# A change to a kernel

A Trainium2 kernel in raw Bass. Each change is traced through the code before it is run; then its result is given, and at the end why.

## The inputs

The reference program's inputs, by name, type and shape:

~~~text
L0_attn_hidden_states: float32 [1, 4096, 256]
L0_attn_position_embeddings: float32 [25, 256]
L0_attn_Wq: float32 [256, 256]
L0_attn_Wk: float32 [256, 256]
L0_attn_Wv: float32 [256, 256]
L0_attn_Wpost: float32 [256, 256]
L0_attn_Wrel: float32 [256, 256]
L0_attn_per_dim_scale: float32 [32]
L0_ffn_norm_weight: float32 [256]
L0_ffn_router_weight: float32 [8, 256]
L0_ffn_gate_up_weight: float32 [8, 1408, 256]
L0_ffn_down_weight: float32 [8, 256, 704]
L0_ffn_residual_alpha: float32 []
~~~

## The kernel

This version passes the check below. Parts that the changes do not touch are left out, as marked.

~~~python
from contextlib import ExitStack
import numpy as np
import concourse.bass as bass
from concourse import mybir
ALU = mybir.AluOpType
ACT = mybir.ActivationFunctionType
F32 = mybir.dt.float32
F32R = mybir.dt.float32r
I32 = mybir.dt.int32
AX_X = mybir.AxisListType.X
P = 128
T, D = 4096, 256
KD = D // P
H, DH = 8, 32
HM = 5
HC = P // DH
CHUNK, PAST = 12, 12
CTX = CHUNK + PAST
NPOS = CTX + 1
# ... lines 20 to 22 left out
LN_EPS, RMS_EPS = 1e-5, 1e-6
GB = 9
GQ = GB * CHUNK
GK = GQ + PAST
NWIN = 3
NG = -(-(-(-T // CHUNK)) // GB)
# ... lines 29 to 32 left out
HV = DH + 1
E, HID = 8, 704
TT = T // P
NB = (2 * T + E * (P - 1)) // P
NB_MIN = 2 * T // P
HALF = HID // 2
HCH = -(-HID // P)
HIDP = HCH * P
GU_COLS = KD * 2 * HID
WC = GU_COLS + HCH * D
NRING = 3
HI, LO = 0, 1
PASSES = ((HI, HI), (HI, LO), (LO, HI))
REST = HID - (HCH - 1) * P
NPC = 4
PC = WC // NPC
NST = 4
# ... lines 50 to 52 left out
PCS = 2 * NPC
# ... lines 54 to 57 left out
C_ID, C_TRI, C_ONE, C_IOTA = 0, P, 2 * P, 3 * P
# ... lines 59 to 65 left out
NC = C_OUT + GK
def constants():
# ... lines 68 to 74 left out
    before = blk[PAST:][None, :] - blk[:, None]
# ... lines 76 to 80 left out
    row = (blk + 1) * CHUNK + np.tile(np.arange(CHUNK), GB + 1)
# ... lines 82 to 84 left out
def program(nc, x, pos_t, wq, wk, wv, wpost, wrel, dim_scale, norm_w, router_t, w_raw, alpha, const_d,
            xn_d, nrm_d, bd_d, w_split, out):
    with ExitStack() as ctx:
# ... lines 88 to 94 left out
        def sem(name):
            return ctx.enter_context(nc.semaphore(name))
        psum = ctx.enter_context(nc.psum_tensor("psum", [P, 8, 512], F32))
        const = sb("const", [P, NC])
        att_w = sb("att_w", [P, 2, KD, D])
# ... lines 100 to 103 left out
        q_scale = sb("q_scale", [P, 8])
# ... lines 105 to 112 left out
        ident = const[:, C_ID:C_ID + P]
# ... lines 114 to 120 left out
        w_ring = sb("w_ring", [P, NRING, 2, WC], F32R)
        raw_at = cursor[0]
        raw = sb("raw", [P, NST, PC])
        vp_raw = sb("vp_raw", [P, 2, KD, D], at=raw_at)
        xn_all = sb("xn_all", [P, TT, D], at=ring_at)
        x_all = sb("x_all", [P, TT, D], at=ring_at + 2 * 2 * WC * 4)
        spare = sb("spare", [P, 15, D])
        def tile8(i):
            return spare[:, i, :].rearrange("p (t e) -> p t e", e=E)
# ... lines 130 to 137 left out
        win = at["win"].rearrange("p (b d) -> p b d", b=NWIN + 1)
# ... lines 139 to 142 left out
        v1 = at["v1"].rearrange("p (b h n) -> p b h n", b=5, h=H)
# ... lines 144 to 147 left out
        o_sb = at["o"].rearrange("p (h n) -> p h n", h=H)
# ... lines 149 to 160 left out
        small = sb("small", [P, 8, TT])
# ... lines 162 to 168 left out
        tab = spare[:, 13, 0:3 * NB].rearrange("p (a n) -> p a n", n=NB)
        rt_w = sb("rt_w", [P, 2, KD, E])
        nwp = sb("nwp", [P, KD])
# ... lines 172 to 178 stand in the diff
        s_const = sem("s_const")
        s_dim = sem("s_dim")
        s_small = sem("s_small")
        s_attw = sem("s_attw")
        s_vpw = sem("s_vpw")
# ... lines 184 to 188 left out
        s_raw = [sem(f"s_raw{i}") for i in range(NST)]
        s_hi = sem("s_hi")
        s_spl = sem("s_spl")
        s_wst = [sem(f"s_wst{i}") for i in range(PCS)]
        s_w = sem("s_w")
        s_st = sem("s_st")
        s_rt = sem("s_rt")
        s_sq = sem("s_sq")
        s_xn = sem("s_xn")
        s_nrm = sem("s_nrm")
        s_ra = sem("s_ra")
        s_xnst = [sem(f"s_xnst{i}") for i in range(5)]
        s_nrmst = sem("s_nrmst")
        s_nt = sem("s_nt")
        s_nte = sem("s_nte")
        s_lg = sem("s_lg")
# ... lines 205 to 209 left out
        s_rel = sem("s_rel")
        s_qs = sem("s_qs")
        s_ini = sem("s_ini")
# ... lines 213 to 218 stand in the diff
        s_te = sem("s_te")
        s_q = sem("s_q")
# ... lines 221 to 253 left out
        s_htb = sem("s_htb")
        s_htl = sem("s_htl")
# ... lines 256 to 267 stand in the diff
        NRT = 4
        def window(g):
            return g % NWIN if g < NG - 1 else NWIN
        def tokens(g):
            return min((g + 1) * GQ, T) - g * GQ
        def stores(g, b):
            return sum(i % 2 == b for i in range(g + 1))
        def piece(n):
            return E - 1 - n // NPC, slice(n % NPC * PC, (n % NPC + 1) * PC)
        def split_slot(e):
            return e if e < NRING else e % 2
# ... lines 279 to 294 stand in the diff
            elif NB_MIN <= b < NB:
                with eng.If(blocks > b):
                    work(b)
# ... lines 298 to 322 stand in the diff
                sp.dma_start(rows(xn_d, i), xn_all[:, first:last, :]).then_inc(s_xnst[i], 16)
            def rows_stored(done, g):
                for i, (first, last) in enumerate(PARTS):
                    if max(g * GQ - PAST, 0) < last * P and (g + 1) * GQ > first * P:
                        sp.wait_ge(done[i], 16)
            def store_normed(i):
                sp.wait_ge(s_nrm, (i + 1) * NRT)
                sp.dma_start(nrm_d[i * NRT * P:(i + 1) * NRT * P, :].rearrange("(t p) d -> p t d", p=P),
# ... lines 331 to 343 stand in the diff
                sp.dma_start(xw[PAST:PAST + tokens(g), g % NXW, :], x[g * GQ:g * GQ + tokens(g), :]).then_inc(
                    s_xr[g % NXW], 16)
            def flat_out(g):
                sp.wait_ge(s_bde, g + 1)
                sp.dma_start(bd_d[g], bd[0:GQ, g % 2, :, :].rearrange("q n h -> q (n h)")).then_inc(s_bdw[g % 2], 16)
            def shift_in(g):
# ... lines 350 to 359 left out
                sp.dma_start(dst[r:GQ, :], src[NODD:GB]).then_inc(s_band[b], 16)
            def load_raw(n):
                if n < NSPL:
                    e, cols = piece(n)
                    if n == 0:
                        sp.wait_ge(s_vpl, 1)
                    if n >= NST:
                        sp.wait_ge(s_spl, n - NST + 1)
                    sp.dma_start(raw[:, n % NST, :], w_raw[e, :, cols]).then_inc(s_raw[n % NST], 16)
            def load_expert(e, i):
                sp.wait_ge(s_w, 1 + 16 * ((e - NRING) * LPE + i))
# ... lines 371 to 379 stand in the diff
            for n in range(NST):
                load_raw(n)
            for s in range(NG + NSTEP):
                for n in pieces(s - 1):
                    load_raw(n + NST)
# ... lines 385 to 390 left out
                if 5 <= s:
                    g = s - 5
                    sp.wait_ge(s_r2, g + 1)
                    sp.dma_start(out[g * GQ:g * GQ + tokens(g), :], res[PAST:PAST + tokens(g), g % 2, :]).then_inc(
                        s_out[g % 2], 16)
# ... lines 396 to 405 stand in the diff
            for e in range(NRING, E):
                done = sp.value_load(first_blk[0:1, e - 2:e - 1], min_val=1, max_val=NB)
# ... lines 408 to 410 left out
            sp.wait_ge(s_w, 1 + 16 * (E - NRING) * LPE)
# ... lines 412 to 414 left out
        def _(pool):
            def normed(t):
                pool.wait_ge(s_xn, t + 1)
                pool.tensor_scalar(x_all[:, t, :], xn_all[:, t, :], s_tok[:, t:t + 1], None, ALU.mult).then_inc(s_nrm, 1)
            def add_x(g):
                pool.wait_ge(s_xr[g % NXW], 16 * (g // NXW + 1))
                pool.wait_ge(s_win[window(g)], 16 * windows(g))
                pool.tensor_tensor(xw[0:GK, g % NXW, :], xw[0:GK, g % NXW, :], win[0:GK, window(g), :],
                                   ALU.add).then_inc(s_xs, 1)
            def split(n):
                e, cols = piece(n)
                hi, lo = w_ring[:, split_slot(e), HI, cols], w_ring[:, split_slot(e), LO, cols]
                pool.wait_ge(s_hi, n + 1)
                pool.tensor_tensor(lo, raw[:, n % NST, :], hi.bitcast(F32), ALU.subtract).then_inc(s_spl, 1)
                if e >= NRING:
                    pool.wait_ge(s_spl, n + 1)
                    pool.dma_start(w_split[e, :, :, cols], w_ring[:, split_slot(e), :, cols].bitcast(F32)).then_inc(
                        s_wst[n % PCS], 16)
            def gather(b):
                if b >= NXG:
                    pool.wait_ge(s_xt, b - NXG + 1)
                pool.indirect_dma_start(
# ... lines 437 to 447 stand in the diff
                    pool.wait_ge(s_nrmst, 16 * (TT // NRT))
                    pool.wait_ge(s_rel, 1)
# ... lines 450 to 453 left out
                if 0 <= s - 3 < NG:
                    g = s - 3
                    pool.wait_ge(s_ex, g + 1)
# ... lines 457 to 463 stand in the diff
            def scatter(b):
                pool.wait_ge(s_y, b + 1)
                pool.wait_ge(s_sc, 16 * b)
                pool.indirect_dma_start(
                    out=out, out_offset=bass.IndirectOffsetOnAxis(ap=sca_i[:, b:b + 1], axis=0),
                    in_=y[:, b % 2, :], in_offset=None, bounds_check=T - 1, oob_is_err=False,
                    compute_op=ALU.add).then_inc(s_sc, 16)
# ... lines 471 to 481 left out
        def _(act):
            act.wait_ge(s_qs, 1)
# ... lines 484 to 503 stand in the diff
                    act.wait_ge(s_up, b - 1)
                loaded = act.value_load(blk_load[0:1, b:b + 1], min_val=1, max_val=1 + 16 * LPE * (E - NRING))
                act.wait_ge(s_w, loaded)
                for k in range(KD):
                    ins = act.activation(xT[:, b % 2, HI, k, :], psum[:, x_bank(b), k * P:(k + 1) * P], ACT.Copy,
                                         scale=nwp[:, k:k + 1])
                ins.then_inc(s_xte, 1)
            def evac_x(g):
# ... lines 512 to 516 left out
                act.activation(xnT[:, g % 2, :, :], turned, ACT.Copy).then_inc(s_te, 1)
            def repeat(g):
# ... lines 519 to 521 left out
                for a in range(2):
                    rel = shifted[0:GQ, g % 2, a, :, :].rearrange("p (r n) h -> p h r n", r=1)
                    ins = act.activation(spread[0:GQ, :, a, :, :],
                                         rel.to_broadcast([GQ, H, HK // CHUNK, CHUNK]), ACT.Copy)
                ins.then_inc(s_rep, 1)
# ... lines 527 to 534 stand in the diff
                    g = s - 3
                    act.wait_ge(s_s, g + 1)
                    sc = psum[0:GK, 0:HC, 0:KD * GQ]
                    act.activation(sc, sc, ACT.Tanh, scale=1.0 / SOFTCAP).then_inc(s_th, 1)
                    act.wait_ge(s_th, g + 1)
                    if g >= 2:
# ... lines 541 to 547 stand in the diff
                    act.wait_ge(s_v, s + 1)
                    if s == 0:
                        act.wait_ge(s_ini, 5)
                    if s >= 5:
# ... lines 552 to 568 stand in the diff
            def silu(b):
                act.wait_ge(s_gt, b + 1)
# ... lines 571 to 574 left out
            def round_h(b):
# ... lines 576 to 578 left out
                act.activation(hT[:, b % 2, HI, :, :].rearrange("p (a k) n -> p a (k n)", a=2),
                               psum[:, 4:6, 0:3 * P], ACT.Copy).then_inc(s_hta, 1)
# ... lines 581 to 586 left out
        def _(dve):
            chain = [0]
            def link(ins):
                chain[0] += 1
                ins.then_inc(s_rt, 1)
                dve.wait_ge(s_rt, chain[0])
# ... lines 593 to 602 stand in the diff
            dve.tensor_tensor(q_scale[:, 2:3], q_scale[:, 1:2], q_scale[:, 6:7], ALU.max).then_inc(s_qs, 1)
            dve.wait_ge(s_ea, 1)
            dve.tensor_scalar(q_scale[:, 4:5], q_scale[:, 3:4], 1.0, None, ALU.add).then_inc(s_qs, 1)
            dve.wait_ge(s_ea, 2)
            dve.wait_ge(s_qs, 2)
# ... lines 608 to 610 left out
            link(dve.reciprocal(q_scale[:, 6:7], q_scale[:, 6:7]))
            link(dve.scalar_tensor_tensor(out=q_scale[:, 6:7], in0=q_scale[:, 5:6], scalar=q_scale[:, 6:7],
                                          in1=q_scale[:, 7:8], op0=ALU.mult, op1=ALU.add))
            link(dve.tensor_tensor(q_scale[:, 6:7], q_scale[:, 6:7], q_scale[:, 3:4], ALU.mult))
            link(dve.scalar_tensor_tensor(out=q_scale[:, 6:7], in0=q_scale[:, 1:2], scalar=0.0,
# ... lines 616 to 622 stand in the diff
                            dve.wait_ge(s_x[n], 16)
                    ins = dve.bn_stats(st6[:, t, :], x_all[:, t, :])
                link(ins)
# ... lines 626 to 672 stand in the diff
                link(dve.tensor_reduce(small[:, 0, :], tile8(0), AX_X, ALU.max))
                dve.tensor_tensor(tile8(1), tile8(0), row(0, S8), ALU.subtract).then_inc(s_ra, 1)
                yield
                dve.wait_ge(s_ea, 3)
                link(dve.tensor_reduce(small[:, 1, :], tile8(2), AX_X, ALU.add))
# ... lines 678 to 696 stand in the diff
                link(dve.tensor_tensor(small[:, 2, :], small[:, 0, :], small[:, 1, :], ALU.add))
                link(dve.reciprocal(small[:, 2, :], small[:, 2, :]))
# ... lines 699 to 704 stand in the diff
                    ins = dve.tensor_tensor_scan(tile8(14)[:, :, e], ones[:, 0:TT], tile8(13)[:, :, e], 0.0,
                                                 ALU.mult, ALU.add)
                link(ins)
                yield
                link(dve.tensor_scalar(e8i[:, 0, :], tile8(14)[:, TT - 1, :], float(P - 1), float(P), ALU.add, ALU.max))
                link(dve.tensor_scalar(e8i[:, 1, :], e8i[:, 0, :], 7, 7, ALU.logical_shift_right, ALU.logical_shift_left))
                link(dve.tensor_copy(e8[:, 0, :], e8i[:, 1, :]))
# ... lines 712 to 717 stand in the diff
                dve.tensor_scalar(first_blk[:, :], e8i[0:1, 2, :], 7, None, ALU.logical_shift_right).then_inc(s_tab, 1)
                link(dve.tensor_tensor(tile8(14), tile8(14), tile8(13), ALU.subtract))
                link(dve.tensor_tensor(tile8(14), tile8(14),
                                       e8[:, 2, :].rearrange("p (a e) -> p a e", a=1).to_broadcast(S8), ALU.add))
                link(dve.tensor_tensor(tile8(14), psum[:, 4, 0:TT * E].rearrange("p (t e) -> p t e", e=E), tile8(14),
                                       ALU.add))
                for k in range(2):
                    yield
                    link(dve.tensor_tensor(tile8(8), tile8(14), tile8(10 + k), ALU.mult))
                    link(dve.tensor_reduce(small[:, 3, :], tile8(8), AX_X, ALU.add))
                    link(dve.tensor_copy(sl_i[:, 0, :], small[:, 3, :]))
                    link(dve.tensor_scalar(sl_i[:, 1, :], sl_i[:, 0, :], P - 1, None, ALU.bitwise_and))
                    link(dve.tensor_scalar(sl_i[:, 2, :], sl_i[:, 0, :], 7, 7, ALU.logical_shift_right,
# ... lines 731 to 736 stand in the diff
                                       e8[0:1, 1, :].rearrange("p (a e) -> p a e", a=1).to_broadcast([1, NB, E]),
                                       ALU.is_ge))
                link(dve.tensor_reduce(bef[:, 0, :], be[:, :, :], AX_X, ALU.add))
                link(dve.tensor_scalar(bef[:, 0, :], bef[:, 0, :], float(E - 1), None, ALU.min))
                link(dve.tensor_scalar(bef[:, 3, :], bef[:, 0, :], 1.0 - NRING, 0.0, ALU.add, ALU.max))
                dve.tensor_scalar(blk_load[:, :], bef[:, 3, :], 16.0 * LPE, 1.0, ALU.mult, ALU.add).then_inc(s_tab, 1)
# ... lines 743 to 745 left out
                dve.tensor_tensor(blk_slot[:, :], bef[:, 0, :], bef[:, 2, :], ALU.add).then_inc(s_w, 1)
# ... lines 747 to 750 left out
                for j in range(NBAT):
# ... lines 752 to 759 left out
                    dve.tensor_tensor(ohb[:, j % 2, :, 0, :], ohb[:, j % 2, :, 0, :],
                                      per(const[:, C_TOK + t:C_TOK + t + TB], NB), ALU.mult).then_inc(s_oh, 1)
                yield
                dve.wait_ge(s_inv, 2 * TT)
# ... lines 764 to 770 left out
                dve.tensor_scalar(sca_i[:, :], tab[:, 2, :], -1.0, None, ALU.add).then_inc(s_tab, 1)
                yield
            def hidden(b):
# ... lines 774 to 779 left out
                dve.tensor_tensor(hb[:, b % 2, HID:HIDP], psum[:, 3, HALF - REST:HALF], sg[:, b % 2, HID - REST:HID],
                                  ALU.mult).then_inc(s_h, 1)
            def rest_x(b):
                dve.wait_ge(s_xte, b + 1)
                for k in range(KD):
                    ins = dve.scalar_tensor_tensor(out=xT[:, b % 2, LO, k, :], in0=psum[:, x_bank(b), k * P:(k + 1) * P],
                                                   scalar=nwp[:, k:k + 1], in1=xT[:, b % 2, HI, k, :].bitcast(F32),
# ... lines 787 to 805 stand in the diff
                    dve.wait_ge(s_pv, g + 1)
                    pv = psum[0:GQ, 6, 0:H * HV].rearrange("p (h n) -> p h n", h=H)
                    dve.reciprocal(rden[0:GQ, :], pv[:, :, DH:HV].rearrange("p h n -> p (h n)")).then_inc(s_rc, 1)
# ... lines 809 to 811 left out
                    dve.tensor_tensor(o_sb[0:GQ, :, :], pv[:, :, 0:DH],
                                      rden[0:GQ, :].rearrange("p (h n) -> p h n", n=1).to_broadcast([GQ, H, DH]),
                                      ALU.mult).then_inc(s_o, 1)
                if 0 <= s - 3 < NG:
                    g = s - 3
                    dve.wait_ge(s_ex, g + 1)
                    dve.tensor_tensor(ex[0:GK, g % 2, HM:H, :], ex[0:GK, g % 2, HM:H, :],
                                      mask.rearrange("p (a n) -> p a n", a=1).to_broadcast([GK, H - HM, GQ]),
                                      ALU.mult).then_inc(s_mkd, 1)
                if 0 <= s - 5 < NG:
# ... lines 822 to 826 left out
                    dve.tensor_tensor(res[0:GK, g % 2, :], psum[0:GK, 7, 0:D], xw[0:GK, g % NXW, :],
                                      ALU.add).then_inc(s_r2, 1)
                if 0 <= s - 4 < NG:
# ... lines 830 to 835 left out
                    dve.wait_ge(s_oth, g + 1)
# ... lines 837 to 842 stand in the diff
                        dve.wait_ge(s_s, s - 3)
                    dve.tensor_scalar(kT[:, s % 4, :, :], psum[:, 1, 0:KD * GK].rearrange("p (k n) -> p k n", k=KD),
                                      float(K_SCALE), None, ALU.mult).then_inc(s_ke, 1)
                    dve.wait_ge(s_bd, s + 1)
                    if s >= 2:
                        dve.wait_ge(s_bdw[s % 2], 16 * (s // 2))
                    dve.tensor_copy(bd[0:GQ, s % 2, :, :],
                                    psum[0:GQ, 5, D:D + H * NPOS].rearrange("p (h n) -> p n h", h=H)).then_inc(s_bde, 1)
                if s == NG:
                    rest_x(0)
                if s == NG + 3:
                    hidden(0)
                    rest_x(1)
            def rest_h(b):
                dve.wait_ge(s_hta, b + 1)
                dve.tensor_tensor(hT[:, b % 2, LO, :, :].rearrange("p (a k) n -> p a (k n)", a=2), psum[:, 4:6, 0:3 * P],
                                  hT[:, b % 2, HI, :, :].bitcast(F32).rearrange("p (a k) n -> p a (k n)", a=2),
                                  ALU.subtract).then_inc(s_htl, 1)
# ... lines 861 to 863 left out
            def weigh(b):
# ... lines 865 to 867 left out
                dve.tensor_scalar(y[:, b % 2, :], psum[:, 6, 0:D], slot_w[:, b:b + 1], None, ALU.mult).then_inc(s_y, 1)
# ... lines 869 to 874 left out
        @block.tensor
# ... lines 876 to 900 stand in the diff
                mm(psum[:, 4, 0:TT * E], tri, hot, True, True).then_inc(s_cnt, 1)
                mm(psum[:, 4, TT * E:2 * TT * E], ones, hot, True, True).then_inc(s_cnt, 1)
            def tables(j):
                if 0 <= j < NBAT:
                    pe.wait_ge(s_oh, j + 1)
                    for n in range(TB):
                        mm(psum[:, 4, 0:2 * NB], oh[:, j % 2, n, :], ohb[:, j % 2, n, :, :].rearrange("p a n -> p (a n)"),
                           j == 0 and n == 0, j == NBAT - 1 and n == TB - 1).then_inc(s_inv, 1)
            def turn(g):
                pe.wait_ge(s_win[window(g)], 16 * windows(g))
                if g:
                    pe.wait_ge(s_te, g)
                    pe.wait_ge(s_xvl, g)
                if g >= 4:
                    pe.wait_ge(s_ex, g - 3)
                for k in range(KD):
                    ins = pe.matmul(psum[:, 2, k * GK:(k + 1) * GK], win[0:GK, window(g), k * P:(k + 1) * P], perm_in,
                                    start=True, stop=True, is_transpose=True)
                ins.then_inc(s_t, 1)
# ... lines 920 to 932 left out
            def gate_up(b):
                slots[b] = pe.value_load(blk_slot[0:1, b:b + 1], min_val=0, max_val=NRING - 1)
                pe.wait_ge(s_xtl, b + 1)
                for j in (0, 1, 2, 3) if b else (2, 3, 0, 1):
# ... lines 937 to 942 left out
                    for k in range(KD):
                        for px, pw in PASSES:
                            first = (k * 2 * HID) + j * HALF
# ... lines 946 to 962 left out
            def down(b):
# ... lines 964 to 968 left out
                for c in range(HCH):
                    for ph, pw in PASSES if c < HCH - 1 else PASSES[:2]:
                        first = GU_COLS + c * D
# ... lines 972 to 1052 left out
            def biases(s):
                pe.wait_ge(s_qe, s + 1)
                pe.wait_ge(s_ve, s + 1)
                for k in range(KD):
# ... lines 1057 to 1070 stand in the diff
                if s == S_HOT:
                    count()
# ... lines 1073 to 1096 stand in the diff
                    turn_x(0)
                if s == NG + 3:
# ... lines 1099 to 1112 left out
def kernel(**inputs):
# ... lines 1114 to 1135 left out
    args = [nc.dram_tensor("in_" + n, a.shape, mybir.dt.from_np(a.dtype), kind="ExternalInput").ap() for n, a in arrays.items()]
    args.append(nc.dram_tensor("xn_d", (T, D), F32, kind="Internal").ap())
    args.append(nc.dram_tensor("nrm_d", (T, D), F32, kind="Internal").ap())
    args.append(nc.dram_tensor("bd_d", (NG, GQ, NPOS * H), F32, kind="Internal").ap())
    args.append(nc.dram_tensor("w_split", (E, P, 2, WC), F32, kind="Internal").ap())
    args.append(nc.dram_tensor("out", (T, D), F32, kind="ExternalOutput").ap())
# ... lines 1142 to 1144 left out
~~~

## The check

Each version is built for the chip and then run in the instruction-level simulator with its race detector on. The run must end, and the outputs must be finite and agree with the reference within bounds. A version can fail by a data race, a semaphore race, a deadlock, NaN or inf, wrong values, a read of memory that it has not written, or a refusal by the build. The simulator fills memory that was never written with NaN and refuses most reads of bytes that still belong to an earlier tile.

## Change 1, to the kernel above

~~~diff
--- before.py
+++ after.py
@@ -172,7 +172,7 @@
         s_tok = sb("s_tok", [P, TT])
         wrel_s = xg[:, 0:2, :]
         pos_s = xg[:, 2, 0:KD * NPOS].rearrange("p (k n) -> p k n", k=KD)
-        nrmT = spare[:, 8:10, :].rearrange("p a (k n) -> p a k n", k=KD)
+        xnt = [spare[:, 8 + 2 * i:10 + 2 * i, :].rearrange("p t (k n) -> p t k n", k=KD) for i in range(2)]
         oh = spare[:, 0:4, :].rearrange("p (b a) n -> p b (a n)", b=2).rearrange("p b (t n) -> p b t n", n=P)
         ohb = spare[:, 4:9, :].rearrange("p a n -> p (a n)")[:, 0:2 * TB * 2 * NB].rearrange(
             "p (b t a n) -> p b t a n", b=2, a=2, n=NB)
@@ -213,6 +213,8 @@
         s_win = [sem(f"s_win{i}") for i in range(NWIN + 1)]
         s_xr = [sem(f"s_xr{i}") for i in range(NXW)]
         s_xs = sem("s_xs")
+        s_nb = sem("s_nb")
+        s_rb = sem("s_rb")
         s_rtw = sem("s_rtw")
         s_stok = sem("s_stok")
         s_t = sem("s_t")
@@ -256,12 +258,12 @@
         s_dn = sem("s_dn")
         s_y = sem("s_y")
         s_sc = sem("s_sc")
-        TPS = 4
-        S_A = -(-TT // TPS) + 1
-        S_HOT = S_A + 3
-        S_OH = S_HOT + 4
+        UNITS = TT // 2
+        UPS = 4
+        S_R = UNITS // UPS + 1
+        S_HOT = S_R + 5
+        S_OH = S_R + 12
         NBAT = 2 * TT // TB
-        S_TAB = S_OH + NBAT
         XCH = TT // 4
         X0 = XCH // 2
         PARTS = [(0, X0), (X0, XCH)] + [(i * XCH, (i + 1) * XCH) for i in range(1, TT // XCH)]
@@ -279,16 +281,24 @@
         def split_stores(n):
             return sum(piece(m)[0] >= NRING for m in range(n % PCS, n, PCS))
         NSPL = E * NPC
-        XN_PER = 6
-        def xn_tiles(s):
-            return range(XCH + XN_PER * s, min(XCH + XN_PER * (s + 1), TT)) if s >= 0 else range(XCH)
+        CHUNKS = [(0, X0), (X0, XCH), (XCH, XCH + 12), (XCH + 12, TT)]
+        S_N = 2
+        NPS = 4
         def pieces(s):
             n = s - 4 if s < 8 else s - 6 if s >= 10 else -1
             return range(n, n + 1) if 0 <= n < NSPL else range(0)
         def x_bank(b):
             return {0: 4, 1: 5}.get(b, 7)
+        def near_rows(g):
+            t0 = g * GQ - PAST if g else 0
+            end, rows = g * GQ + GQ, []
+            while t0 < end:
+                n = min(end, (t0 // P + 1) * P) - t0
+                rows.append((t0 // P, t0 % P, t0 - (g * GQ - PAST), n))
+                t0 += n
+            return rows
         def windows(g):
-            return sum(window(i) == window(g) for i in range(g + 1))
+            return sum(len(near_rows(i)) if i < NWIN else 1 for i in range(g + 1) if window(i) == window(g))
         def stage(eng, blocks, b, work):
             if 0 <= b < NB_MIN:
                 work(b)
@@ -298,25 +308,35 @@
         block = ctx.enter_context(nc.Block())
         @block.sync
         def _(sp):
-            for i in range(HC):
-                sp.dma_start(q_scale[DH * i:DH * (i + 1), 1:2], dim_scale).then_inc(s_dim, 16)
             def rows(dram, i):
                 first, last = PARTS[i]
                 return dram[first * P:last * P, :].rearrange("(t p) d -> p t d", p=P)
-            for i, (first, last) in enumerate(PARTS):
+            def load_part(i):
+                first, last = PARTS[i]
                 sp.dma_start(x_all[:, first:last, :], rows(x, i)).then_inc(s_x[i], 16)
-                if i == 0:
-                    sp.dma_start(const[:, :], const_d).then_inc(s_const, 16)
+            load_part(0)
+            for i in range(HC):
+                sp.dma_start(q_scale[DH * i:DH * (i + 1), 1:2], dim_scale).then_inc(s_dim, 16)
+            sp.dma_start(const[:, :], const_d).then_inc(s_const, 16)
+            load_part(1)
+            for i, w in enumerate((wq, wk)):
+                sp.dma_start(att_w[:, i, :, :], w.rearrange("(k p) e -> p k e", p=P)).then_inc(s_attw, 16)
+            for i, w in enumerate((wv, wpost)):
+                sp.dma_start(vp_raw[:, i, :, :], w.rearrange("(k p) e -> p k e", p=P)).then_inc(s_vpw, 16)
+            sp.dma_start(pos_s[:, :, :], pos_t.rearrange("(k p) e -> p k e", p=P)).then_inc(s_rb, 16)
+            sp.dma_start(wrel_s, wrel.rearrange("(k p) e -> p k e", p=P)).then_inc(s_rb, 16)
+            sp.wait_ge(s_ini, 5)
+            for g in range(NWIN):
+                for tile, first, row, n in near_rows(g):
+                    sp.wait_ge(s_xn, tile + 1)
+                    sp.dma_start(win[row:row + n, window(g), :], xn_all[first:first + n, tile, :]).then_inc(
+                        s_win[window(g)], 16)
+            for i in range(2, len(PARTS)):
+                load_part(i)
+            sp.dma_start(rt_w[:, 0, :, :], router_t.rearrange("(k p) e -> p k e", p=P)).then_inc(s_small, 16)
             for k in range(KD):
                 sp.dma_start(nwp[:, k:k + 1], norm_w[:, k * P:(k + 1) * P].rearrange("a p -> p a")).then_inc(s_small, 16)
             sp.dma_start(al[:, 0:1], alpha.to_broadcast([P, 1])).then_inc(s_small, 16)
-            sp.dma_start(rt_w[:, 0, :, :], router_t.rearrange("(k p) e -> p k e", p=P)).then_inc(s_small, 16)
-            sp.dma_start(pos_s[:, :, :], pos_t.rearrange("(k p) e -> p k e", p=P)).then_inc(s_small, 16)
-            sp.dma_start(wrel_s, wrel.rearrange("(k p) e -> p k e", p=P)).then_inc(s_small, 16)
-            for i, w in enumerate((wv, wpost)):
-                sp.dma_start(vp_raw[:, i, :, :], w.rearrange("(k p) e -> p k e", p=P)).then_inc(s_vpw, 16)
-            for i, w in enumerate((wq, wk)):
-                sp.dma_start(att_w[:, i, :, :], w.rearrange("(k p) e -> p k e", p=P)).then_inc(s_attw, 16)
             def store_xn(i):
                 first, last = PARTS[i]
                 sp.wait_ge(s_xn, last)
@@ -331,13 +351,12 @@
                              x_all[:, i * NRT:(i + 1) * NRT, :]).then_inc(s_nrmst, 16)
             def load_window(g):
                 b = window(g)
-                if g >= NWIN and b < NWIN:
+                if b < NWIN:
                     sp.wait_ge(s_t, g - NWIN + 1)
                     sp.wait_ge(s_xs, g - NWIN + 1)
                 rows_stored(s_xnst, g)
-                first = 0 if g else PAST
-                sp.dma_start(win[first:PAST + tokens(g), b, :],
-                             xn_d[g * GQ - PAST + first:g * GQ + tokens(g), :]).then_inc(s_win[b], 16)
+                sp.dma_start(win[0:PAST + tokens(g), b, :],
+                             xn_d[g * GQ - PAST:g * GQ + tokens(g), :]).then_inc(s_win[b], 16)
             def load_x(g):
                 if g >= NXW:
                     sp.wait_ge(s_r2, g - NXW + 1)
@@ -371,9 +390,6 @@
                 half, cols = i // NPC, slice(i % NPC * PC, (i % NPC + 1) * PC)
                 sp.dma_start(w_ring[:, e % NRING, half, cols].bitcast(F32), w_split[e, :, half, cols]).then_inc(s_w, 16)
             store_xn(0)
-            sp.wait_ge(s_ini, 5)
-            for g in range(NWIN):
-                load_window(g)
             store_xn(1)
             load_x(0)
             load_x(1)
@@ -396,10 +412,10 @@
                 if s < NG:
                     shift_in(s)
                 for i in range(2, len(PARTS)):
-                    if s == i:
+                    if s == i - 1:
                         store_xn(i)
-                if 0 <= s - 2 < TT // NRT:
-                    store_normed(s - 2)
+                if 0 <= s - S_N - 1 < TT // NRT:
+                    store_normed(s - S_N - 1)
             sp.wait_ge(s_tab, 7)
             for i in range(PCS):
                 sp.wait_ge(s_wst[i], 16 * split_stores(NSPL + i))
@@ -437,11 +453,14 @@
                     out=xg[:, b % NXG, :], out_offset=None, in_=nrm_d,
                     in_offset=bass.IndirectOffsetOnAxis(ap=gat_i[:, b:b + 1], axis=0),
                     bounds_check=T - 1, oob_is_err=False).then_inc(s_g[b % NXG], 16)
+            pool.memset(win[:, 0, :], 0.0).then_inc(s_ini, 1)
+            pool.memset(win[:, NWIN, :], 0.0).then_inc(s_ini, 1)
+            pool.memset(v1[:, :, :, DH:HV], 1.0).then_inc(s_ini, 1)
+            pool.memset(o_sb[:, :, :], 0.0).then_inc(s_ini, 1)
             pool.memset(xw[:, :, :], 0.0).then_inc(s_ini, 1)
             pool.wait_ge(s_vph, 1)
             pool.tensor_tensor(vp_w[:, LO, :, :, :], vp_raw[:, :, :, :], vp_w[:, HI, :, :, :].bitcast(F32),
                                ALU.subtract).then_inc(s_vpl, 1)
-            pool.wait_ge(s_stok, 1)
             for s in range(NG + 3):
                 if s == NG - 1:
                     pool.wait_ge(s_tab, 7)
@@ -457,7 +476,9 @@
                     pool.tensor_tensor(ex[0:GK, g % 2, 0:HM, :], ex[0:GK, g % 2, 0:HM, :],
                                        mask.rearrange("p (a n) -> p a n", a=1).to_broadcast([GK, HM, GQ]),
                                        ALU.mult).then_inc(s_mk, 1)
-                for t in range(TPS * s, min(TPS * (s + 1), TT)):
+                if s == S_N:
+                    pool.wait_ge(s_stok, 1)
+                for t in range(NPS * (s - S_N), min(NPS * (s - S_N + 1), TT)) if s >= S_N else ():
                     normed(t)
                 for n in pieces(s):
                     split(n)
@@ -484,20 +505,37 @@
             act.activation(q_scale[:, 3:4], q_scale[:, 2:3], ACT.Exp, scale=-1.0).then_inc(s_ea, 1)
             act.wait_ge(s_qs, 2)
             act.activation(q_scale[:, 5:6], q_scale[:, 4:5], ACT.Ln).then_inc(s_ea, 1)
-            for i, c in enumerate((slice(0, X0), slice(X0, TT))):
+            def normalise(i):
+                first, last = CHUNKS[i]
                 act.wait_ge(s_st, i + 1)
-                act.activation(small[:, 0, c], small[:, 1, c], ACT.Sqrt).then_inc(s_sq, 1)
+                act.activation(small[:, 0, first:last], small[:, 1, first:last], ACT.Sqrt).then_inc(s_sq, 1)
+                act.wait_ge(s_nb, i + 1)
+                for t in range(first, last):
+                    act.activation(xn_all[:, t, :], x_all[:, t, :], ACT.Identity, bias=small[:, 6, t:t + 1],
+                                   scale=small[:, 2, t:t + 1]).then_inc(s_xn, 1)
+            def unit_evac(u):
+                act.wait_ge(s_nt, u + 1)
+                if u >= 2:
+                    act.wait_ge(s_lg, u - 1)
+                act.activation(xnt[u % 2].rearrange("p t k n -> p (t k n)"), psum[:, 6 + u % 2, :],
+                               ACT.Copy).then_inc(s_nte, 1)
+            def round_piece(n):
+                e, cols = piece(n)
+                if n == NPC:
+                    for i in range(len(PARTS)):
+                        act.wait_ge(s_xnst[i], 16)
+                    act.wait_ge(s_nrm, TT)
+                    act.wait_ge(s_nt, UNITS)
+                if e == 2:
+                    act.wait_ge(s_nrmst, 16 * (TT // NRT))
+                if n >= PCS:
+                    act.wait_ge(s_wst[n % PCS], 16 * split_stores(n))
+                act.wait_ge(s_raw[n % NST], 16 * (n // NST + 1))
+                act.activation(w_ring[:, split_slot(e), HI, cols], raw[:, n % NST, :], ACT.Copy).then_inc(s_hi, 1)
+            normalise(0)
+            normalise(1)
             act.wait_ge(s_vpw, 32)
             act.activation(vp_w[:, HI, :, :, :], vp_raw[:, :, :, :], ACT.Copy).then_inc(s_vph, 1)
-            act.wait_ge(s_st, 3)
-            act.activation(small[:, 3, :], small[:, 4, :], ACT.Sqrt).then_inc(s_sq, 1)
-            def normed_evac(t):
-                if t < TT:
-                    act.wait_ge(s_nt, t + 1)
-                    if t >= 2:
-                        act.wait_ge(s_lg, t - 1)
-                    act.activation(nrmT[:, t % 2, :, :], psum[:, 4, D:2 * D].rearrange("p (k n) -> p k n", k=KD),
-                                   ACT.Copy).then_inc(s_nte, 1)
             def round_x(b):
                 act.wait_ge(s_xt, b + 1)
                 if b >= 2:
@@ -527,8 +565,9 @@
             act.wait_ge(s_qs, 3)
             evac_x(0)
             for s in range(NG + NSTEP):
-                tile = TPS * (s - 1) if 1 <= s < S_A else TT
-                if s == S_A + 1:
+                for n in pieces(s):
+                    round_piece(n)
+                if s == S_R + 1:
                     act.wait_ge(s_ra, 1)
                     act.activation(tile8(2), tile8(1), ACT.Exp).then_inc(s_ea, 1)
                 if 0 <= s - 3 < NG:
@@ -541,7 +580,6 @@
                         act.wait_ge(s_pv, g - 1)
                     act.activation(ex[0:GK, g % 2, :, :].rearrange("p (i h) n -> p i (h n)", i=HC), sc, ACT.Exp,
                                    scale=SOFTCAP).then_inc(s_ex, 1)
-                normed_evac(tile)
                 if 0 <= s - 2 < NG:
                     repeat(s - 2)
                 if s < NG:
@@ -552,17 +590,26 @@
                         act.wait_ge(s_pv, s - 4)
                     act.activation(v1[0:GK, s % 5, :, 0:DH], psum[0:GK, 5, 0:D].rearrange("p (h n) -> p h n", h=H),
                                    ACT.Copy).then_inc(s_ve, 1)
-                normed_evac(tile + 1)
+                if s < UNITS // UPS:
+                    unit_evac(UPS * s)
                 if s + 1 < NG:
                     evac_x(s + 1)
-                normed_evac(tile + 2)
+                if s < UNITS // UPS:
+                    unit_evac(UPS * s + 1)
                 if s < NG:
                     act.wait_ge(s_q, s + 1)
                     if s >= 4:
                         act.wait_ge(s_s, s - 3)
                     act.activation(qT[:, s % 4, :, :], psum[:, 0, 0:KD * GQ].rearrange("p (k n) -> p k n", k=KD),
                                    ACT.Copy, scale=q_scale[:, 0:1]).then_inc(s_qe, 1)
-                normed_evac(tile + 3)
+                if s < UNITS // UPS:
+                    unit_evac(UPS * s + 2)
+                    unit_evac(UPS * s + 3)
+                if s < 2:
+                    normalise(2 + s)
+                if s == 1:
+                    act.wait_ge(s_st, len(CHUNKS) + 1)
+                    act.activation(small[:, 3, :], small[:, 4, :], ACT.Sqrt).then_inc(s_sq, 1)
                 if s == NG:
                     act.wait_ge(s_xs, NG)
                     round_x(0)
@@ -593,10 +640,6 @@
             def row(i, shape):
                 return small[:, i, :].rearrange("p (t a) -> p t a", a=1).to_broadcast(shape)
             S8 = [P, TT, E]
-            dve.memset(v1[:, :, :, DH:HV], 1.0).then_inc(s_ini, 1)
-            dve.memset(o_sb[:, :, :], 0.0).then_inc(s_ini, 1)
-            dve.memset(win[:, 0, :], 0.0).then_inc(s_ini, 1)
-            dve.memset(win[:, NWIN, :], 0.0).then_inc(s_ini, 1)
             link(dve.memset(rel_bd[:, :, :, :], 0.0))
             dve.wait_ge(s_dim, 16 * HC)
             link(dve.tensor_scalar(q_scale[:, 6:7], q_scale[:, 1:2], -1.0, None, ALU.mult))
@@ -616,7 +659,7 @@
                                           in1=q_scale[:, 6:7], op0=ALU.max, op1=ALU.add))
             dve.tensor_scalar(q_scale[:, 0:1], q_scale[:, 6:7], float(Q_SCALE), None, ALU.mult).then_inc(s_qs, 1)
             mean, var = mv[:, :, 0], mv[:, :, 1]
-            def statistics(i, first, last):
+            def tile_stats(first, last):
                 for t in range(first, last):
                     for n, part in enumerate(PARTS):
                         if t == part[0]:
@@ -626,47 +669,29 @@
                 for t in range(first, last):
                     ins = dve.bn_aggr(mv[:, t, :], st6[:, t, :])
                 link(ins)
-                dve.tensor_scalar(small[:, 1, first:last], var[:, first:last], LN_EPS, None, ALU.add).then_inc(s_st, 1)
-                dve.wait_ge(s_sq, i)
-                link(dve.reciprocal(small[:, 2, first:last], small[:, 0, first:last]))
-            def layernorm(t):
-                dve.tensor_scalar(xn_all[:, t, :], x_all[:, t, :], mean[:, t:t + 1], small[:, 2, t:t + 1],
-                                  ALU.subtract, ALU.mult).then_inc(s_xn, 1)
-            statistics(1, 0, X0)
-            for t in range(X0):
-                layernorm(t)
-            statistics(2, X0, TT)
-            for t in range(X0, XCH):
-                layernorm(t)
-            link(dve.tensor_tensor(small[:, 5, :], small[:, 2, :], small[:, 2, :], ALU.mult))
-            link(dve.tensor_tensor(small[:, 5, :], small[:, 5, :], var, ALU.mult))
-            dve.tensor_scalar(small[:, 4, :], small[:, 5, :], RMS_EPS, None, ALU.add).then_inc(s_st, 1)
-            dve.wait_ge(s_sq, 3)
-            dve.reciprocal(s_tok[:, :], small[:, 3, :]).then_inc(s_stok, 1)
-            dve.wait_ge(s_small, 16 * 6)
-            dve.tensor_tensor(rt_w[:, 1, :, :], rt_w[:, 0, :, :],
-                              nwp[:, :].rearrange("p (k a) -> p k a", a=1).to_broadcast([P, KD, E]),
-                              ALU.mult).then_inc(s_rtw, 1)
-            def round_piece(n):
-                e, cols = piece(n)
-                if n == NPC:
-                    for i in range(len(PARTS)):
-                        dve.wait_ge(s_xnst[i], 16)
-                    dve.wait_ge(s_nrm, TT)
-                    dve.wait_ge(s_nt, TT)
-                if e == 2:
-                    dve.wait_ge(s_nrmst, 16 * (TT // NRT))
-                if n >= PCS:
-                    dve.wait_ge(s_wst[n % PCS], 16 * split_stores(n))
-                dve.wait_ge(s_raw[n % NST], 16 * (n // NST + 1))
-                dve.tensor_copy(w_ring[:, split_slot(e), HI, cols], raw[:, n % NST, :]).then_inc(s_hi, 1)
+            def spread_of(i):
+                c = slice(*CHUNKS[i])
+                dve.tensor_scalar(small[:, 1, c], var[:, c], LN_EPS, None, ALU.add).then_inc(s_st, 1)
+                dve.wait_ge(s_sq, i + 1)
+                link(dve.reciprocal(small[:, 2, c], small[:, 0, c]))
+                dve.scalar_tensor_tensor(out=small[:, 6, c], in0=mean[:, c], scalar=-1.0, in1=small[:, 2, c],
+                                         op0=ALU.mult, op1=ALU.mult).then_inc(s_nb, 1)
+            def token_scale():
+                link(dve.tensor_tensor(small[:, 5, :], small[:, 2, :], small[:, 2, :], ALU.mult))
+                link(dve.tensor_tensor(small[:, 5, :], small[:, 5, :], var, ALU.mult))
+                dve.tensor_scalar(small[:, 4, :], small[:, 5, :], RMS_EPS, None, ALU.add).then_inc(s_st, 1)
+                dve.wait_ge(s_sq, len(CHUNKS) + 1)
+                dve.reciprocal(s_tok[:, :], small[:, 3, :]).then_inc(s_stok, 1)
+            for i in range(2):
+                tile_stats(*CHUNKS[i])
+                spread_of(i)
             for k in range(KD):
                 dve.wait_ge(s_rel, 1)
                 for i in range(HC):
                     dve.tensor_copy(rel_bd[DH * i:DH * (i + 1), k, i, :],
-                                    psum[DH * i:DH * (i + 1), 6, k * NPOS:(k + 1) * NPOS]).then_inc(s_qs, 1)
+                                    psum[DH * i:DH * (i + 1), 3, k * NPOS:(k + 1) * NPOS]).then_inc(s_qs, 1)
             def routing():
-                dve.wait_ge(s_lg, TT)
+                dve.wait_ge(s_lg, UNITS)
                 dve.wait_ge(s_stok, 1)
                 link(dve.tensor_tensor(tile8(0), psum[:, 4, 0:TT * E].rearrange("p (t e) -> p t e", e=E),
                                        s_tok[:, :].rearrange("p (t a) -> p t a", a=1).to_broadcast(S8), ALU.mult))
@@ -678,19 +703,27 @@
                 link(dve.reciprocal(small[:, 1, :], small[:, 1, :]))
                 link(dve.tensor_tensor(tile8(3), tile8(2), row(1, S8), ALU.mult))
                 eidx = const[:, C_EXP:C_EXP + E].rearrange("p (a e) -> p a e", a=1).to_broadcast(S8)
-                def choose(prob, best, hot):
-                    link(dve.tensor_reduce(small[:, best, :], prob, AX_X, ALU.max))
-                    link(dve.tensor_tensor(tile8(8), prob, row(best, S8), ALU.is_equal))
+                def best(prob, row_of):
+                    link(dve.tensor_reduce(small[:, row_of, :], prob, AX_X, ALU.max))
+                def first_of(prob, row_of):
+                    link(dve.tensor_tensor(tile8(8), prob, row(row_of, S8), ALU.is_equal))
                     link(dve.scalar_tensor_tensor(out=tile8(9), in0=tile8(8), scalar=-float(E), in1=eidx,
                                                   op0=ALU.mult, op1=ALU.add))
+                def hot_of(hot):
                     link(dve.tensor_reduce(small[:, 7, :], tile8(9), AX_X, ALU.min))
                     link(dve.tensor_scalar(small[:, 7, :], small[:, 7, :], float(E), None, ALU.add))
                     link(dve.tensor_tensor(hot, eidx, row(7, S8), ALU.is_equal))
-                choose(tile8(3), 0, tile8(10))
+                best(tile8(3), 0)
+                yield
+                first_of(tile8(3), 0)
+                hot_of(tile8(10))
                 yield
                 link(dve.scalar_tensor_tensor(out=tile8(4), in0=tile8(10), scalar=-4.0, in1=tile8(3),
                                               op0=ALU.mult, op1=ALU.add))
-                choose(tile8(4), 1, tile8(11))
+                best(tile8(4), 1)
+                first_of(tile8(4), 1)
+                yield
+                hot_of(tile8(11))
                 dve.tensor_tensor(tile8(12), tile8(10), tile8(11), ALU.add).then_inc(s_cnt, 1)
                 yield
                 link(dve.tensor_scalar(al[:, 1:2], al[:, 0:1], ALPHA_LO, ALPHA_HI, ALU.max, ALU.min))
@@ -699,6 +732,7 @@
                 link(dve.tensor_scalar(small[:, 2, :], small[:, 2, :], al[:, 1:2], None, ALU.mult))
                 link(dve.tensor_tensor(small[:, 0, :], small[:, 0, :], small[:, 2, :], ALU.mult))
                 link(dve.tensor_tensor(small[:, 1, :], small[:, 1, :], small[:, 2, :], ALU.mult))
+                yield
                 dve.wait_ge(s_cnt, 3)
                 link(dve.tensor_copy(tile8(13), psum[:, 4, TT * E:2 * TT * E].rearrange("p (t e) -> p t e", e=E)))
                 for e in range(E):
@@ -712,6 +746,7 @@
                 link(dve.tensor_tensor_scan(e8[:, 1, :], ones[:, 0:E], e8[:, 0, :], 0.0, ALU.mult, ALU.add))
                 link(dve.tensor_tensor(e8[:, 2, :], e8[:, 1, :], e8[:, 0, :], ALU.subtract))
                 link(dve.tensor_copy(e8i[:, 1, :], e8[:, 1, :]))
+                yield
                 dve.tensor_scalar(in_use[:, 0:1], e8i[0:1, 1, E - 1:E], 7, None, ALU.logical_shift_right).then_inc(s_tab, 1)
                 dve.tensor_scalar(in_use[:, 1:2], e8i[0:1, 1, E - 1:E], 3, None, ALU.logical_shift_right).then_inc(s_tab, 1)
                 link(dve.tensor_copy(e8i[:, 2, :], e8[:, 2, :]))
@@ -731,6 +766,7 @@
                                            ALU.logical_shift_left))
                     link(dve.tensor_copy(small[:, 4 + k, :], sl_i[:, 1, :]))
                     link(dve.tensor_copy(small[:, 6 + k, :], sl_i[:, 2, :]))
+                yield
                 link(dve.tensor_tensor(be[:, :, :],
                                        const[0:1, C_BLK:C_BLK + NB].rearrange("p (n a) -> p n a", a=1).to_broadcast(
                                            [1, NB, E]),
@@ -787,19 +823,16 @@
                                                    op0=ALU.mult, op1=ALU.subtract)
                 ins.then_inc(s_xtl, 1)
             route = routing()
-            steps = [S_A, S_A + 1, S_A + 2, S_HOT, S_HOT + 1, S_HOT + 2, S_HOT + 3]
-            steps += list(range(S_OH, S_TAB + 1))
             def rest_v(g):
                 dve.wait_ge(s_te, g + 1)
                 dve.tensor_tensor(xv[:, LO, :, :], psum[:, 2, 0:KD * GK].rearrange("p (k n) -> p k n", k=KD),
                                   xv[:, HI, :, :].bitcast(F32), ALU.subtract).then_inc(s_xvl, 1)
             rest_v(0)
             for s in range(NG + NSTEP):
-                for t in xn_tiles(s):
-                    layernorm(t)
-                for n in pieces(s):
-                    round_piece(n)
-                if s in steps:
+                if s < 2:
+                    first, last = CHUNKS[2 + s]
+                    tile_stats(first, (first + last) // 2)
+                if S_R <= s <= S_OH + NBAT:
                     next(route)
                 if 0 <= s - 4 < NG:
                     g = s - 4
@@ -837,6 +870,16 @@
                     dve.tensor_tensor(oT_lo[:, :, :], o_ps, oT_hi[:, :, :].bitcast(F32), ALU.subtract).then_inc(s_ote, 1)
                 if s + 1 < NG:
                     rest_v(s + 1)
+                if s < 2:
+                    tile_stats((first + last) // 2, last)
+                    spread_of(2 + s)
+                if s == 0:
+                    dve.wait_ge(s_small, 16 * 4)
+                    dve.tensor_tensor(rt_w[:, 1, :, :], rt_w[:, 0, :, :],
+                                      nwp[:, :].rearrange("p (k a) -> p k a", a=1).to_broadcast([P, KD, E]),
+                                      ALU.mult).then_inc(s_rtw, 1)
+                if s == 1:
+                    token_scale()
                 if s < NG:
                     dve.wait_ge(s_k, s + 1)
                     if s >= 4:
@@ -876,25 +919,26 @@
         def _(pe):
             def mm(out_ap, lhs, rhs, first, last):
                 return pe.matmul(out_ap, lhs, rhs, start=first, stop=last)
-            pe.wait_ge(s_small, 16 * 6)
-            pe.wait_ge(s_const, 16)
-            for m in range(KD):
-                for k in range(KD):
-                    ins = mm(psum[:, 6, m * NPOS:(m + 1) * NPOS], wrel_s[:, k, m * P:(m + 1) * P], pos_s[:, k, :],
-                             k == 0, k == KD - 1)
-            ins.then_inc(s_rel, 1)
-            def logits(t):
-                if 1 <= t <= TT:
-                    u = t - 1
-                    pe.wait_ge(s_nte, u + 1)
-                    for k in range(KD):
-                        ins = mm(psum[:, 4, u * E:(u + 1) * E], nrmT[:, u % 2, k, :], rt_w[:, 1, k, :], k == 0, k == KD - 1)
+            def unit(u):
+                if u < UNITS:
+                    pe.wait_ge(s_xn, 2 * u + 2)
+                    if u >= 2:
+                        pe.wait_ge(s_nte, u - 1)
+                    for j in range(2):
+                        for k in range(KD):
+                            ins = pe.transpose(psum[:, 6 + u % 2, (j * KD + k) * P:(j * KD + k + 1) * P],
+                                               xn_all[:, 2 * u + j, k * P:(k + 1) * P], ident)
+                    ins.then_inc(s_nt, 1)
+                if 1 <= u:
+                    pe.wait_ge(s_nte, u)
+                    if u == 1:
+                        pe.wait_ge(s_rtw, 1)
+                    for j in range(2):
+                        for k in range(KD):
+                            t = 2 * (u - 1) + j
+                            ins = mm(psum[:, 4, t * E:(t + 1) * E], xnt[(u - 1) % 2][:, j, k, :], rt_w[:, 1, k, :],
+                                     k == 0, k == KD - 1)
                     ins.then_inc(s_lg, 1)
-                if t < TT:
-                    pe.wait_ge(s_xn, t + 1)
-                    for k in range(KD):
-                        ins = pe.transpose(psum[:, 4, D + k * P:D + (k + 1) * P], xn_all[:, t, k * P:(k + 1) * P], ident)
-                    ins.then_inc(s_nt, 1)
             def count():
                 pe.wait_ge(s_cnt, 1)
                 hot = spare[:, 12, :]
@@ -1057,14 +1101,18 @@
                     ins = mm(psum[0:GQ, 5, D + k * HC * NPOS:D + (k + 1) * HC * NPOS], qT[:, s % 4, k, :],
                              rel_bd[:, k, :, :].rearrange("p h n -> p (h n)"), True, True)
                 ins.then_inc(s_bd, 1)
+            pe.wait_ge(s_const, 16)
+            turn(0)
+            pe.wait_ge(s_rb, 32)
+            for m in range(KD):
+                for k in range(KD):
+                    ins = mm(psum[:, 3, m * NPOS:(m + 1) * NPOS], wrel_s[:, k, m * P:(m + 1) * P], pos_s[:, k, :],
+                             k == 0, k == KD - 1)
+            ins.then_inc(s_rel, 1)
             pe.wait_ge(s_attw, 32)
+            pe.wait_ge(s_qs, 3)
             pe.wait_ge(s_vpl, 1)
-            pe.wait_ge(s_qs, 3 + KD * HC)
-            pe.wait_ge(s_ini, 5)
-            turn(0)
-            pe.wait_ge(s_rtw, 1)
             for s in range(NG + NSTEP):
-                tile = TPS * (s - 1) if 1 <= s <= S_A else TT + 1
                 if s == NG + 3:
                     pe.wait_ge(s_spl, NSPL - 1)
                     gate_up(0)
@@ -1073,24 +1121,32 @@
                 tables(s - S_OH - 1)
                 if 0 <= s - 3 < NG:
                     scores(s - 3)
-                logits(tile)
+                if s == UNITS // UPS:
+                    unit(UNITS)
                 if 0 <= s - 4 < NG:
                     values(s - 4)
                 if s < NG:
                     rows_v(s)
-                logits(tile + 1)
+                if s < UNITS // UPS:
+                    unit(UPS * s)
                 if 0 <= s - 5 < NG:
                     project(s - 5)
                 if 0 <= s - 4 < NG:
                     turn_out(s - 4)
                 if s + 1 < NG:
                     turn(s + 1)
-                logits(tile + 2)
+                if s < UNITS // UPS:
+                    unit(UPS * s + 1)
                 if s < NG:
                     queries_keys(s)
-                logits(tile + 3)
+                if s < UNITS // UPS:
+                    unit(UPS * s + 2)
+                if s == 0:
+                    pe.wait_ge(s_qs, 3 + KD * HC)
                 if s < NG:
                     biases(s)
+                if s < UNITS // UPS:
+                    unit(UPS * s + 3)
                 if s == NG:
                     pe.wait_ge(s_tab, 7)
                     pe.wait_ge(s_nrmst, 16 * (TT // NRT))
~~~

### Trace

**Step 1. The hunks in diff order.**
- `nrmT` becomes `xnt`, two views of `spare[8:10]` and `spare[10:12]`.
- New semaphores `s_nb`, `s_rb`.
- Constants: `UNITS=16`, `UPS=4`, `S_R=5`, `S_HOT=10`, `S_OH=17`.
- `CHUNKS` = (0,4),(4,8),(8,20),(20,32); `near_rows`; `windows` counts several DMAs.
- SP: new load order; windows 0 to 2 come from `xn_all`; `s_small` drops to 4 DMAs; `s_rb` gets 2; store steps move.
- Pool: takes over four memsets (`s_ini`); `normed` starts at s=2.
- ACT: `normalise` (`s_sq`, `s_xn`), `unit_evac` (banks 6, 7, `s_nte`), `round_piece` (`s_hi`).
- DVE: `tile_stats`, `spread_of`, `token_scale`; rel read from bank 3; more yields in `routing`; `rt_w` product moved into step 0.
- PE: `unit` replaces `logits`; rel matmuls go to bank 3; the `s_rtw` wait moves into `unit`.

**Step 2. `near_rows` and `s_win`.** g=0 gives (tile 0, first 0, row 12, n 108). g=1 gives (0,96,0,32),(1,0,32,88). g=2 gives (1,76,0,52),(2,0,52,68). So windows 0, 1, 2 reach 16, 32, 32. `windows(0)=1`, `windows(1)=2`, `windows(3)=2`, `windows(4)=3`, and for g=37 (window 3) it is 1. Each wait asks for the full sum, and all 120 rows of windows 1 and 2 are written. Rows 0 to 11 of window 0 come from the Pool memset, which SP's `sp.wait_ge(s_ini, 5)` puts before the DMA. Counts agree.

**Step 3. PE lost its own `s_ini` wait. Does `turn(0)` read early?** It waits `s_win[0]`, and that DMA was issued after SP's `s_ini` wait. Closed through SP.

**Step 4. Prologue liveness.** DVE finishes the `q_scale` chain, then `tile_stats(0,4)` and `spread_of(0)`: `s_st`=1. ACT `normalise(0)` raises `s_sq` to 1, waits `s_nb` 1, and emits `s_xn` 1 to 4. Chunk 1 gives `s_sq`=2 and `s_xn`=8. SP then loads the windows. PE does `turn(0)`, waits `s_rb` 32 and raises `s_rel`; DVE copies bank 3 into `rel_bd`, `s_qs`=11. ACT raises `s_vph`, Pool `s_vpl`, ACT evacuates x(0), and DVE runs `rest_v(0)`. All engines can enter step 0 with `s_sq`=2.

**Step 5. Step 0 on PE.** In order: `rows_v(0)`; `unit(0)` (waits `s_xn` 2, raises `s_nt` to 1); `turn(1)`; `unit(1)`; `queries_keys(0)`; `unit(2)`; the `s_qs` wait; `biases(0)`; `unit(3)`. Inside `unit(1)` the transposes raise `s_nt` to 2, then come `pe.wait_ge(s_nte, u)` and `if u == 1: pe.wait_ge(s_rtw, 1)`. PE goes no further until `s_rtw`=1. Who raises it?

**Step 6. Step 0 on DVE.** The single increment of `s_rtw` sits under `if s == 0:` after `tile_stats((first + last) // 2, last)` and `spread_of(2 + s)`. `spread_of(2)` raises `s_st` to 3, then executes `dve.wait_ge(s_sq, i + 1)`, that is `s_sq` ≥ 3. The `rt_w` product lies behind this wait on the same in-order stream. The bn_stats before it need only x parts 2 and 3, and `rest_v(1)` needs ACT's evacuation of `turn(1)`; both can proceed.

**Step 7. Step 0 on ACT.** The increments of `s_sq` are in `normalise` and the later token Sqrt. The prologue supplied two. The third is in `normalise(2)`, called by `if s < 2: normalise(2 + s)`. Ahead of it in the same step stand `act.wait_ge(s_q, s + 1)`, `unit_evac(UPS * s + 2)` and `unit_evac(UPS * s + 3)`. `unit_evac(2)` begins with `act.wait_ge(s_nt, u + 1)`, that is `s_nt` ≥ 3. Could ACT pass this? The third `s_nt` comes only from the transposes of `unit(2)`, which PE issues after `unit(1)`. The body of `queries_keys` is left out, so the place of the `s_q` increment is not shown, but the `s_nt` wait alone suffices.

**Step 8. The cycle.** PE in `unit(1)` waits `s_rtw` 1; DVE in `spread_of(2)` waits `s_sq` 3; ACT in `unit_evac(2)` (or sooner at `s_q`) waits `s_nt` 3; PE has reached `s_nt` 2 and stands in `unit(1)`. Does Pool or SP break it? Neither increments `s_rtw`, `s_sq` or `s_nt` in the printed lines. Could PE run `unit(2)` ahead? The Trainium skill's page "TensorE: Matmul & The Clock Gate" says only LDWEIGHTS is pulled ahead and that matmuls keep program order; a semaphore wait on the stream also stands between. The cycle holds on every schedule.

**Step 9. Remaining places.**
- Banks 6 and 7: `unit(16)` at s=4 waits `s_nte` 16 before `values(0)`, so the transposed tiles have left both banks. Bank 4 logits take 32*8=256 columns, and each two-matmul group finishes before the next `start`.
- Routing yields: five were added to the old total; `range(S_R, S_OH + NBAT)` inclusive has NBAT+13 calls against the old NBAT+8. Balanced.
- Overwriting `xn_all`: piece 4 at s=10 waits `s_xnst`, `s_nrm` 32 and `s_nt` 16. The window DMAs are covered because PE waited `s_win` in `turn(0)`, `turn(1)` and `turn(2)` before `unit(15)`.
- `spare` 10 to 12: the omitted views cannot be checked; `routing` itself waits `s_lg` 16.
- `scalar_tensor_tensor` into `small[:, 6, c]` uses SBUF operands, and the preceding `link` orders its read of row 2.

**Step 10. Weighing.** No fault was found ahead of step 0, and the data paths examined are otherwise ordered. The three-engine cycle PE → DVE → ACT → PE in step 0 depends on no timing. The expected result is that the kernel stops there, with `s_rtw`=0, `s_sq`=2 and `s_nt`=2.

Verdict before the run: it deadlocks (chance of passing: 3 in 100).

### Result

The version deadlocked.

~~~text
DeadlockException: Deadlock detected!
simulate(): machine quiescent with 53 timeline(s) still parked — deadlock:
  core 0 I-131: parked on SemWait { wait: SyncWait { sync_type: semaphore, id: 177, ant_name: Some("s_bde"), wait_mode: sem_ge_imm, wait_value: Some(1), wait_reg: None }, receive_overhead_ns: 0 }
  core 0 I-2020: parked on SemWait { wait: SyncWait { sync_type: semaphore, id: 170, ant_name: Some("s_q"), wait_mode: sem_ge_imm, wait_value: Some(1), wait_reg: None }, receive_overhead_ns: 8 }
  core 0 I-4506: parked on SemWait { wait: SyncWait { sync_type: semaphore, id: 131, ant_name: Some("s_sq"), wait_mode: sem_ge_imm, wait_value: Some(3), wait_reg: None }, receive_overhead_ns: 7 }
[cut]
~~~

## Trying a fix

Steps 5 to 8 found this fault. The parked `s_sq` wait for 3 is DVE's in `spread_of(2)`; the `s_q` wait for 1 is ACT's in step 0, ahead of `normalise(2)`. The `s_bde` wait is downstream. Producing `s_rtw` before `spread_of(2)` cuts the cycle.

~~~diff
--- before.py
+++ after.py
@@ -871,7 +871,4 @@
                 if s + 1 < NG:
                     rest_v(s + 1)
-                if s < 2:
-                    tile_stats((first + last) // 2, last)
-                    spread_of(2 + s)
                 if s == 0:
                     dve.wait_ge(s_small, 16 * 4)
@@ -879,4 +876,7 @@
                                       nwp[:, :].rearrange("p (k a) -> p k a", a=1).to_broadcast([P, KD, E]),
                                       ALU.mult).then_inc(s_rtw, 1)
+                if s < 2:
+                    tile_stats((first + last) // 2, last)
+                    spread_of(2 + s)
                 if s == 1:
                     token_scale()
~~~

DVE now needs only the four `s_small` DMAs and `rest_v(1)`, whose `turn(1)` precedes PE's wait. `s_rtw` then frees `unit(1)`, `queries_keys(0)`, `unit(2)`, `biases(0)` and `unit(3)`, so ACT can reach `normalise(2)` and raise `s_sq` to 3. SP issues those DMAs after windows that need only tiles 0 to 2, so no new cycle appears. Counts and data are unchanged. The main risk is a later fault in left-out lines that this deadlock hid. Chance of passing: 82 in 100.

The patched version passed the check.

The run confirms that the cycle is gone and that no later fault shows in this check; it was not run on a chip. The patch cures the fault and keeps the change. The forecast's "DVE now needs only" is too narrow: `tile_stats(8, 14)` also waits for `s_x[2]`. `spread_of(2)` now also comes after the wait for `s_small` at 64. By the printed code the product could also stand before the loop, after `spread_of(1)`.

## Why change 1 failed

The deciding rule comes from the code: a wait cannot be met by an increment that lies behind it in the chain. Before the change both the `rt_w` product and `pe.wait_ge(s_rtw, 1)` stood before the loop, so no engine met that wait with half of step 0 still owed to another. A chip would hang too, since the Trainium skill's page "Debugging Trainium Hangs" names unsatisfiable semaphore waits as a cause.

The trace in hindsight. Steps 5 to 8 decided it, and they hold. Step 7 noted that the place of the `s_q` increment is left out and rested on the `s_nt` wait instead. The message settles that doubt: ACT is parked sooner, at `s_q`, the alternative that step 8 allowed. No parked `s_rtw` wait stands in the printed part of the message; that PE stands there follows from the code, and the patch, which moves only the production of `s_rtw` ahead of `spread_of(2)`, bears it out. Step 9 left the omitted views over `spare` 10 to 12 open, and the deadlock says nothing of them. The pass of the patched version reports no fault there.

To carry over. When a one-time product or a statistics step is moved from a prologue into a pipelined loop, list for each new or moved wait the engine that increments it and every wait that engine meets earlier in its stream, and follow each chain until it ends or returns.
